# A change to a kernel

A Trainium2 kernel in Tile. Each change is traced through the code before it is run; then its result is given, and at the end why.

## The inputs

From the reference program:

~~~python
kernel_name = 'mk_adj_resnorm_d4_adj_256_9939f9'
~~~

The reference program's inputs, by name, type and shape:

~~~text
x: float32 [3327, 256]
adj: int32 [3327, 3327]
L0_gnn_Wq: float32 [128, 256]
L0_gnn_Wk: float32 [128, 256]
L1_gnn_W: float32 [256, 256]
L1_gnn_a: float32 [512, 1]
L2_gnn_Wq: float32 [256, 256]
L2_gnn_bq: float32 [256]
L2_gnn_Wk: float32 [256, 256]
L2_gnn_bk: float32 [256]
L2_gnn_Wv: float32 [256, 256]
L2_gnn_bv: float32 [256]
L3_gnn_W0: float32 [256, 256]
L3_gnn_W1: float32 [256, 256]
L3_gnn_a1: float32 [512, 1]
L3_gnn_W2: float32 [256, 256]
L3_gnn_a2: float32 [512, 1]
L3_gnn_W3: float32 [256, 256]
L3_gnn_a3: float32 [512, 1]
~~~

## The kernel

This version passes the check below. Lines that stand in the diff are not repeated here, as marked.

~~~python
from collections import deque
from contextlib import ExitStack
import concourse.bass as bass
import concourse.tile as tile
from concourse import bass_isa, mybir
from concourse._compat import with_exitstack
from concourse.masks import make_identity
F32 = mybir.dt.float32
I32 = mybir.dt.int32
U8 = mybir.dt.uint8
AF = mybir.ActivationFunctionType
ALU = mybir.AluOpType
AX = mybir.AxisListType
PSUM = bass.MemoryType.PSUM
DRAM = bass.MemoryType.DRAM
# ... lines 16 to 21 stand in the diff
LN_EPS = 1e-5
COS_EPS = 1e-4
TINY = 1e-37
MAGIC = 1597463007.0
@with_exitstack
def gnn_stack(ctx: ExitStack, tc: tile.TileContext, a: dict, N: int, out: bass.AP):
    nc = tc.nc
    NT = (N + P - 1) // P
    NP = NT * P
    NB = (NP + CH - 1) // CH
    LASTP = N - (NT - 1) * P
    assert LASTP == P - 1
    def bw(b):
        return min(CH, NP - b * CH)
    def tiles_of(b):
        return range(4 * b, min(4 * b + 4, NT))
    const = ctx.enter_context(tc.tile_pool(name="const", bufs=1))
    big = ctx.enter_context(tc.tile_pool(name="big", bufs=1))
    wts = ctx.enter_context(tc.tile_pool(name="wts", bufs=1))
    cols = ctx.enter_context(tc.tile_pool(name="cols", bufs=2))
    mpool = ctx.enter_context(tc.tile_pool(name="mpool", bufs=2))
    work = ctx.enter_context(tc.tile_pool(name="work", bufs=2))
    dram = ctx.enter_context(tc.tile_pool(name="dram", bufs=1, space=DRAM))
    ps_o = ctx.enter_context(tc.tile_pool(name="ps_o", bufs=5, space=PSUM))
    ps_b = ctx.enter_context(tc.tile_pool(name="ps_b", bufs=3, space=PSUM))
    def bank(name):
        return ps_b.tile([P, CH], F32, tag="pb", name=name)
    ident = const.tile([P, P], F32, name="ident")
    make_identity(nc, ident)
    ones = const.tile([P, P], F32, name="ones")
    nc.vector.memset(ones, 1.0)
    ispad = ident[:, P - 1 : P]
    notpad = const.tile([P, 1], F32, name="notpad")
    nc.vector.tensor_scalar(
        notpad, ispad, -1.0, 1.0, ALU.mult, ALU.add
    )
    V = [
        [big.tile([P, D + 1], F32, name=f"v{i}_{t}") for t in range(NT)]
        for i in range(2)
# ... lines 61 to 67 stand in the diff
        return t
    def load_w(name, pool=wts, tag=None):
        src = a[name].rearrange("(h p) n -> p h n", p=P)
        return load("w_" + name, [P, 2, a[name].shape[1]], src, pool, tag)
    w = {}
    def rsqrt(dst, v, n):
        g = cols.tile([P, n], I32, tag="rs_g", name="rs_g")
        nc.vector.tensor_scalar(g, v.bitcast(I32), -0.5, MAGIC, ALU.mult, ALU.add)
        y = g.bitcast(F32)
        vh = cols.tile([P, n], F32, tag="rs_v", name="rs_v")
        nc.vector.tensor_scalar(vh, v, -0.5, None, ALU.mult)
        for k in range(3):
            q = cols.tile([P, n], F32, tag="rs_q", name="rs_q")
            nc.vector.tensor_tensor(q, y, y, ALU.mult)
            nc.vector.tensor_tensor(q, q, vh, ALU.mult)
            z = dst if k == 2 else cols.tile([P, n], F32, tag="rs_y", name="rs_y")
# ... lines 84 to 90 stand in the diff
                nc.tensor.matmul(
                    pr[:, s * D : (s + 1) * D],
                    ac[:, h, s : s + 1].to_broadcast([P, P]),
                    wt[:, h, :],
                    start=(h == 0),
                    stop=(h == 1),
                )
# ... lines 98 to 106 stand in the diff
        wk = load_w("l2_wk", wts, "scratch2")
        bq = load("bq", [P, 2], a["l2_bq"])
        w["v"] = load_w("l2_wvt")
# ... lines 110 to 115 stand in the diff
                nc.tensor.matmul(
                    pg[:, f * D : (f + 1) * D],
                    wq[:, h, f * P : (f + 1) * P],
                    wk[:, h, :],
                    start=(h == 0),
                    stop=(h == 1),
# ... lines 122 to 127 stand in the diff
                nc.tensor.matmul(
                    pu[:, f : f + 1],
                    wk[:, h, f * P : (f + 1) * P],
                    bq[:, h : h + 1],
                    start=(h == 0),
                    stop=(h == 1),
                )
        u = wts.tile([P, 2], F32, tag="u", name="u")
        nc.scalar.copy(u, pu[:, :2])
        w["G"], w["u"] = G, u
# ... lines 138 to 143 stand in the diff
                nc.tensor.matmul(
                    pw[:, f * D : (f + 1) * D],
                    w0t[:, h, f * P : (f + 1) * P],
                    w1[:, h, :],
                    start=(h == 0),
                    stop=(h == 1),
# ... lines 150 to 155 stand in the diff
                nc.tensor.matmul(
                    pw[:, f * D : (f + 1) * D],
                    w1[:, h, f * P : (f + 1) * P],
                    w0t[:, h, :],
                    start=(h == 0),
                    stop=(h == 1),
# ... lines 162 to 173 stand in the diff
        xT = work.tile([P, 2, CH], F32, tag="x4k", name="xT", bufs=2)
        nc.sync.dma_start(
            xT[:, :, :wd],
            a["xT"].rearrange("(h p) n -> p h n", p=P)[:, :, g * CH : g * CH + wd],
        )
        xTs[g] = xT
    def load_x(g):
        for t in tiles_of(g):
            nc.sync.dma_start(V[0][t][:, :D], a["x"][t * P : (t + 1) * P, :])
    def prep0(g):
        wd = bw(g)
        xT = xTs[g]
        ts_ = tiles_of(g)
        ss = cols.tile([P, 2, 4], F32, tag="ss", name="ss")
        if len(ts_) < 4:
            nc.vector.memset(ss, 1.0)
        qks = []
        for k, t in enumerate(ts_):
            pm = bank("pqk")
            for h in range(2):
                nc.tensor.matmul(
                    pm[:, : 2 * H],
                    xT[:, h, k * P : (k + 1) * P],
                    w["qk"][:, h, :],
                    start=(h == 0),
# ... lines 199 to 232 stand in the diff
    masks = {}
    def new_mask(b):
        return mpool.tile([P, NT * CH], U8, tag="mask", name="mask")
    def mask(b, j, n=1):
        wd = bw(b)
        return masks[b][:, j * wd : (j + n) * wd]
    def fetch_mask(b):
        m = new_mask(b)
        nc.sync.dma_start(m[:, : NT * bw(b)], mask_d[b])
# ... lines 242 to 248 stand in the diff
        nc.sync.dma_start(st[:, : 2 * wd], src[:, j * wd : (j + 2) * wd])
        stages[b, j] = st
    def take_adj(b, j):
        wd = bw(b)
        st = stages.pop((b, j))[:, : 2 * wd]
        nc.vector.tensor_scalar(mask(b, j, 2), st, 0, None, ALU.is_gt)
        if j == 0:
            adj_sum[b] = work.tile([P, 2 * CH], I32, tag="acc", name="acc", bufs=1)
            nc.scalar.copy(adj_sum[b][:, : 2 * wd], st)
        else:
            acc = adj_sum[b][:, : 2 * wd]
            nc.vector.tensor_tensor(acc, acc, st, ALU.add)
    anyadj = {}
# ... lines 262 to 268 stand in the diff
        n = len(tiles_of(b))
        pa = bank("pasum")
        for k in range(n):
            nc.tensor.matmul(
                pa[:, k : k + 1],
                af[:, k * P : (k + 1) * P],
                ones[:, :1],
                start=True,
                stop=True,
            )
        am = cols.tile([P, 4], F32, tag="am0", name="am0")
        nc.vector.tensor_scalar(am[:, :n], pa[:, :n], 0.0, 0.5, ALU.is_gt, ALU.mult)
# ... lines 281 to 287 stand in the diff
        return e
    def weights0(b, j):
# ... lines 290 to 297 stand in the diff
            FT[j // 4][:, 0, (j % 4) * P : (j % 4 + 1) * P],
            FT[b][:, 1, :wd],
            start=True,
            stop=True,
        )
        t_ = work.tile([P, CH], F32, tag="a", name="ex", bufs=3)
        nc.scalar.activation(t_[:, :wd], ps[:, :wd], AF.Exp)
        return masked(b, j, t_)
    gq = {}
    def block2(b):
        wd = bw(b)
        g = work.tile([P, 2, CH], F32, tag="x4k", name="gT", bufs=2)
        for o in range(2):
            pm = bank("pgq")
            for h in range(2):
                nc.tensor.matmul(
                    pm[:, :wd],
                    w["G"][:, h, o * P : (o + 1) * P],
                    FT[b][:, h, :wd],
                    start=(h == 0),
                    stop=(h == 1),
                )
            nc.scalar.activation(
                g[:, o, :wd], pm[:, :wd], AF.Identity, bias=w["u"][:, o : o + 1]
            )
            yield
        gm = cols.tile([P, 2], F32, tag="gm", name="gm")
        nc.vector.tensor_reduce(
            gm, g[:, :, :wd], AX.X, ALU.max, apply_absolute_value=True
        )
        nc.vector.tensor_tensor(gm, gm, gm, ALU.mult)
        g1 = cols.tile([P, 1], F32, tag="g1", name="g1")
        nc.vector.tensor_tensor(g1, gm[:, 0:1], gm[:, 1:2], ALU.add)
        yield
        pn = bank("pn")
        nc.tensor.matmul(pn[:, :1], ones, g1, start=True, stop=True)
        yield
        n2 = cols.tile([P, 1], F32, tag="n2", name="n2")
        nc.vector.tensor_scalar(n2, pn[:, :1], TINY, None, ALU.max)
        off = cols.tile([P, 1], F32, tag="off", name="off")
        rsqrt(off, n2, 1)
        nc.vector.tensor_tensor(off, off, n2, ALU.mult)
        nc.vector.tensor_scalar(off, off, -1.0, 80.0, ALU.mult, ALU.add)
        nc.vector.tensor_scalar(off, off, 0.0, None, ALU.min)
        gq[b] = g, off
    def weights2(b, j):
        wd = bw(b)
        g, off = gq[b]
        ps = bank("ps")
        for h in range(2):
            nc.tensor.matmul(
                ps[:, :wd],
                FT[j // 4][:, h, (j % 4) * P : (j % 4 + 1) * P],
                g[:, h, :wd],
                start=(h == 0),
                stop=(h == 1),
            )
        t_ = work.tile([P, CH], F32, tag="a", name="ex", bufs=3)
        nc.scalar.activation(
            t_[:, :wd], ps[:, :wd], AF.Exp, bias=off, scale=1.0 / D**0.5
        )
        return masked(b, j, t_)
    class Gat:
        def __init__(self, key):
            self.row = w["row_" + key]
            self.sd = cols.tile([P, 2, NT], F32, tag="sd", name="sd")
            self.th = cols.tile([P, NT], F32, tag="th", name="th")
            self.rh = cols.tile([P, NT], F32, tag="rh", name="rh")
            self.nrh = cols.tile([P, NT], F32, tag="nrh", name="nrh")
            self.u = {}
        def scores(self, t, x):
            for i in range(2):
                jk = work.tile([P, D], F32, tag="ejunk", name="ejunk", bufs=2)
                nc.vector.tensor_tensor_reduce(
                    jk,
                    x,
                    self.row[:, i, :],
                    1.0,
                    0.0,
                    ALU.mult,
                    ALU.add,
                    self.sd[:, i, t : t + 1],
                )
        def shift(self, n):
            mx = cols.tile([P, 2], F32, tag="mx", name="mx")
            nc.vector.tensor_reduce(mx, self.sd[:, :, :n], AX.X, ALU.max)
            am = cols.tile([P, 2], F32, tag="am", name="am")
            nc.gpsimd.partition_all_reduce(am, mx, P, bass_isa.ReduceOp.max)
            self.nd = cols.tile([P, 1], F32, tag="nd", name="nd")
            self.nc = cols.tile([P, 1], F32, tag="ncs", name="ncs")
            self.ub = cols.tile([P, 1], F32, tag="ub", name="ub")
            nc.vector.tensor_scalar(self.nd, am[:, 1:2], -BETA, None, ALU.mult)
            nc.vector.tensor_tensor(self.nc, am[:, 0:1], am[:, 1:2], ALU.add)
            nc.vector.tensor_scalar(
                self.nc, self.nc, -BETA, 60.0, ALU.mult, ALU.add
            )
            nc.vector.tensor_scalar(self.nc, self.nc, 0.0, None, ALU.min)
            nc.vector.tensor_tensor(self.ub, self.nc, self.nd, ALU.subtract)
        def keys(self, lo, hi):
            d = self.sd[:, 1, lo:hi]
            nc.scalar.activation(self.th[:, lo:hi], d, AF.Exp, bias=self.nd)
            nc.scalar.activation(
                self.rh[:, lo:hi], d, AF.Exp, bias=self.nc, scale=ALPHA
            )
            nc.vector.tensor_scalar(
                self.nrh[:, lo:hi], self.rh[:, lo:hi], -1.0, None, ALU.mult
            )
        def block(self, b):
            wd = bw(b)
            pb = bank("pbc")
            for k, t in enumerate(tiles_of(b)):
                nc.tensor.transpose(
                    pb[:, k * P : (k + 1) * P],
                    self.sd[:, 0, t : t + 1].to_broadcast([P, P]),
                    ident,
                )
            u = work.tile([P, CH], F32, tag="u", name="u", bufs=2)
            nc.scalar.activation(
                u[:, :wd], pb[:, :wd], AF.Exp, bias=self.ub, scale=BETA
            )
            self.u[b] = u
        def weights(self, b, j):
            wd = bw(b)
            t_ = work.tile([P, CH], F32, tag="a", name="re", bufs=3)
            nc.scalar.activation(
                t_[:, :wd],
                self.u[b][:, :wd],
                AF.Relu,
# ... lines 426 to 432 stand in the diff
                self.rh[:, j : j + 1],
                mask(b, j),
                ALU.add,
                ALU.mult,
            )
            return e
    class Sum:
        def __init__(self):
            self.acc = cols.tile([P, D], F32, tag="xsum", name="xsum")
# ... lines 442 to 483 stand in the diff
                nc.vector.tensor_scalar(
                    z_[:, k : k + 1], pos[k][:, D : D + 1], TINY, None, ALU.max
                )
# ... lines 487 to 511 stand in the diff
                    pl[:, k * P : (k + 1) * P],
# ... lines 513 to 604 stand in the diff
                    for k, t in enumerate(ts_):
                        nc.tensor.transpose(
                            pt[:, k * P : (k + 1) * P],
# ... lines 608 to 615 stand in the diff
                L.gat_next.keys(ts_[0], NT)
        elif b == NB - 2 and L.gat_next is not None:
            L.gat_next.shift(ts_[-1] + 1)
# ... lines 619 to 632 stand in the diff
    ]
    for i in range(2):
# ... lines 635 to 643 stand in the diff
                next(pending[0])
                return
            except StopIteration:
                pending.popleft()
    def ahead(L, b):
        if L.is_gat:
            L.gat.block(b)
# ... lines 651 to 732 stand in the diff
def kernel(**inputs):
    import numpy as np
    import concourse.bacc as bacc
    from concourse.bass_utils import run_bass_kernel_spmd
    g = {k: np.asarray(v) for k, v in inputs.items()}
    N = g["x"].shape[0]
    NT = (N + P - 1) // P
    NP = NT * P
    x = np.zeros((NP, D), np.float32)
    x[:N] = g["x"]
    adj = np.zeros((NP, NP), np.int32)
    adj[:N, :N] = g["adj"].T
    nf = NP // CH
    def blocks(cols, n, wd):
        return cols.reshape(NT, P, n, wd).transpose(2, 1, 0, 3).reshape(n, P, NT * wd)
    def acol(v):
        return np.asarray(v).reshape(2, 2, P).transpose(2, 1, 0)
    arrays = {
        "x": x,
        "xT": x.T,
        "adj_a": blocks(adj[:, : nf * CH], nf, CH),
        "adj_z": blocks(adj[:, nf * CH :], 1, NP - nf * CH)[0],
        "l0_wqk": np.concatenate([g["L0_gnn_Wq"].T, g["L0_gnn_Wk"].T], axis=1),
        "l1_w": g["L1_gnn_W"],
        "l1_wt": g["L1_gnn_W"].T,
        "a_1": acol(g["L1_gnn_a"]),
        "l2_wq": g["L2_gnn_Wq"],
        "l2_wk": g["L2_gnn_Wk"],
        "l2_wvt": g["L2_gnn_Wv"].T,
        "l2_bq": g["L2_gnn_bq"].reshape(2, P).T,
        "l2_bv": g["L2_gnn_bv"],
        "l3_w0t": g["L3_gnn_W0"].T,
        "l3_w1": g["L3_gnn_W1"],
        "a_3a": acol(g["L3_gnn_a1"]),
        "l3_w2": g["L3_gnn_W2"],
        "l3_w2t": g["L3_gnn_W2"].T,
        "a_3b": acol(g["L3_gnn_a2"]),
        "l3_w3": g["L3_gnn_W3"],
        "l3_w3t": g["L3_gnn_W3"].T,
        "a_3c": acol(g["L3_gnn_a3"]),
    }
    arrays = {"in_" + k: np.ascontiguousarray(v) for k, v in arrays.items()}
    nc = bacc.Bacc("TRN2", target_bir_lowering=False, num_devices=1)
    aps = {
        k[3:]: nc.dram_tensor(
            k, v.shape, mybir.dt.from_np(v.dtype), kind="ExternalInput"
        ).ap()
        for k, v in arrays.items()
    }
    o = nc.dram_tensor("out_x", g["x"].shape, F32, kind="ExternalOutput").ap()
    with tile.TileContext(nc) as tc:
        gnn_stack(tc, aps, N, o)
    r = run_bass_kernel_spmd(nc, [arrays], core_ids=[0])
    return r.results[0]["out_x"]
~~~

## The check

Each version is built for the chip and then run in the instruction-level simulator with its race detector on. The run must end, and the outputs must be finite and agree with the reference within bounds. A version can fail by a data race, a semaphore race, a deadlock, NaN or inf, wrong values, a read of memory that it has not written, or a refusal by the build. The simulator fills memory that was never written with NaN and refuses most reads of bytes that still belong to an earlier tile. Tile gives a tile its slot at its first write; tiles of one tag take their slots in the order in which the code first writes them, while other ready work may be reordered; a deadlock over slots is found when the kernel is built. The race detector takes semaphore waits and drains, with what follows from them, as order. Queue order serves between TensorE's matmuls and transposes, except in the row-tile case below; on another engine it does not order a compute instruction's write after an earlier compute instruction's read, whatever the distance. It also counts as data races, when nothing orders them, two engines on one PSUM bank and 32-partition quadrant, reads included; two matmuls from different row tiles of one tiling mode into one bank and quadrant; and two Pool instructions in which different Q7 cores both read or both write the same 16 partitions, the cores being counted from each operand's start partition. A wait on an engine's compute instruction covers its earlier compute instructions. Most reads of SBUF or PSUM bytes last written under another tensor's name are refused, padding included.

## Change 1, to the kernel above

~~~diff
--- before.py
+++ after.py
@@ -16,6 +16,7 @@
 P = 128
 D = 256
 H = 128
+LA = 2
 CH = 512
 ALPHA = 0.01
 BETA = 1.0 - ALPHA
@@ -61,7 +62,10 @@
     ]
     FT = [big.tile([P, 2, CH], F32, name=f"ft{g}") for g in range(NB)]
     mask_d = [dram.tile([P, NT * bw(b)], U8, name=f"mask_d{b}") for b in range(NB)]
-    x3_d = [dram.tile([P, D], F32, name=f"x3_d{t}") for t in range(NT)]
+    x_d = {
+        k: [dram.tile([P, D], F32, name=f"x{k}_d{t}") for t in range(NT)]
+        for k in ("2", "3c")
+    }
     def load(name, shape, src, pool=wts, tag=None):
         t = pool.tile(shape, F32, tag=tag or name, name=name)
         nc.sync.dma_start(t, src)
@@ -84,7 +88,7 @@
             nc.vector.scalar_tensor_tensor(z, q, 1.5, y, ALU.add, ALU.mult)
             y = z
     def gat_rows(key, wt):
-        ac = load("a_" + key, [P, 2, 2], a["a_" + key])
+        ac = w["a_" + key]
         pr = bank("pr")
         for s in range(2):
             for h in range(2):
@@ -98,9 +102,13 @@
         r = wts.tile([P, 2, D], F32, tag="row_" + key, name="row_" + key)
         nc.scalar.copy(r.rearrange("p s d -> p (s d)"), pr)
         w["row_" + key] = r
+    def load_a(key):
+        w["a_" + key] = load("a_" + key, [P, 2, 2], a["a_" + key])
     def setup1():
         w["1"] = load_w("l1_w")
         wt = load_w("l1_wt", wts, "scratch0")
+        load_a("1")
+        yield
         gat_rows("1", wt)
     def setup2():
         wq = load_w("l2_wq", wts, "scratch1")
@@ -110,6 +118,7 @@
         bv = wts.tile([P, D], F32, tag="bv", name="bv")
         nc.sync.dma_start(bv, a["l2_bv"].partition_broadcast(P))
         w["bv"] = bv
+        yield
         pg = bank("pg")
         for f in range(2):
             for h in range(2):
@@ -122,6 +131,7 @@
                 )
         G = wts.tile([P, 2, D], F32, tag="G", name="G")
         nc.scalar.copy(G.rearrange("p s d -> p (s d)"), pg)
+        yield
         pu = bank("pu")
         for f in range(2):
             for h in range(2):
@@ -138,6 +148,8 @@
     def setup3a():
         w0t = load_w("l3_w0t", wts, "scratch1")
         w1 = load_w("l3_w1", wts, "scratch2")
+        load_a("3a")
+        yield
         pw = bank("pw")
         for f in range(2):
             for h in range(2):
@@ -150,6 +162,8 @@
                 )
         w01 = wts.tile([P, 2, D], F32, tag="w01", name="w01")
         nc.scalar.copy(w01.rearrange("p s d -> p (s d)"), pw)
+        w["3a"] = w01
+        yield
         pw = bank("pwt")
         for f in range(2):
             for h in range(2):
@@ -162,12 +176,18 @@
                 )
         w01t = wts.tile([P, 2, D], F32, tag="scratch0", name="w01t")
         nc.scalar.copy(w01t.rearrange("p s d -> p (s d)"), pw)
-        w["3a"] = w01
+        yield
         gat_rows("3a", w01t)
     def setup3(key, n):
         w[key] = load_w(f"l3_w{n}")
         wt = load_w(f"l3_w{n}t", wts, "scratch1")
+        load_a(key)
+        yield
         gat_rows(key, wt)
+    def setups():
+        for g in (setup1(), setup2(), setup3a(), setup3("3b", 2), setup3("3c", 3)):
+            yield from g
+            yield
     xTs = {}
     def load_xT(g):
         wd = bw(g)
@@ -199,34 +219,41 @@
                     stop=(h == 1),
                 )
             qk = work.tile([P, 2 * H], F32, tag="qk", name="qk", bufs=5)
-            nc.vector.tensor_copy(qk, pm[:, : 2 * H])
-            sq = work.tile([P, H], F32, tag="sq0", name="sq0", bufs=1)
-            nc.scalar.activation(
-                sq, pm[:, :H], AF.Square, accum_out=ss[:, 0, k : k + 1]
-            )
-            s = qk[:, H:]
-            jk = work.tile([P, H], F32, tag="sq1", name="sq1", bufs=1)
-            nc.vector.tensor_tensor_reduce(
-                jk, s, s, 1.0, 0.0, ALU.mult, ALU.add, ss[:, 1, k : k + 1]
-            )
+            if g == 1:
+                nc.scalar.copy(qk, pm[:, : 2 * H])
+            else:
+                nc.vector.tensor_copy(qk, pm[:, : 2 * H])
+            for i in range(2):
+                s = qk[:, i * H : (i + 1) * H]
+                c = ss[:, i, k : k + 1]
+                jk = work.tile([P, H], F32, tag=f"sq{i}", name=f"sq{i}", bufs=1)
+                if g == 0 and i == 1:
+                    nc.vector.tensor_tensor_reduce(
+                        jk, s, s, 1.0, 0.0, ALU.mult, ALU.add, c
+                    )
+                else:
+                    nc.scalar.activation(jk, s, AF.Square, accum_out=c)
             qks.append(qk)
         yield
         sf = ss.rearrange("p i k -> p (i k)")
         nc.vector.tensor_scalar(sf, sf, COS_EPS * COS_EPS, None, ALU.max)
         rn = cols.tile([P, 8], F32, tag="rn", name="rn")
         rsqrt(rn, sf, 8)
-        yield
-        for i in (1, 0):
-            pt = bank("pqkT")
-            for k, t in enumerate(ts_):
+        for k in range(len(ts_)):
+            for i in (1, 0):
                 s = qks[k][:, i * H : (i + 1) * H]
                 c = rn[:, 4 * i + k : 4 * i + k + 1]
                 if i == 0:
                     nc.scalar.mul(s, s, c)
                 else:
                     nc.vector.tensor_scalar(s, s, c, None, ALU.mult)
+        yield
+        for i in (1, 0):
+            pt = bank("pqkT")
+            for k, t in enumerate(ts_):
+                s = qks[k][:, i * H : (i + 1) * H]
                 nc.tensor.transpose(pt[:, k * P : (k + 1) * P], s, ident)
-            if i == 1:
+            if i == 1 and g == 0:
                 nc.vector.tensor_copy(FT[g][:, i, :wd], pt[:, :wd])
             else:
                 nc.scalar.copy(FT[g][:, i, :wd], pt[:, :wd])
@@ -242,7 +269,11 @@
         return m
     adj_sum = {}
     stages = {}
-    def load_adj(b, j):
+    adj_order = deque((b, j) for b in range(NB) for j in range(0, NT, 2))
+    def load_adj():
+        if not adj_order:
+            return
+        b, j = adj_order.popleft()
         wd = bw(b)
         st = work.tile([P, 2 * CH], I32, tag="stage", name="stage", bufs=3)
         src = a["adj_a"][b] if wd == CH else a["adj_z"]
@@ -262,7 +293,7 @@
     def sum_adj(b):
         wd = bw(b)
         acc = adj_sum.pop(b)
-        af = work.tile([P, CH], F32, tag="e", name="af", bufs=4)
+        af = work.tile([P, CH], F32, tag="e", name="af", bufs=5)
         nc.vector.tensor_tensor(
             af[:, :wd], acc[:, :wd], acc[:, wd : 2 * wd], ALU.add
         )
@@ -281,7 +312,7 @@
         anyadj[b] = am
     def masked(b, j, t_):
         wd = bw(b)
-        e = work.tile([P, CH], F32, tag="e", name="e", bufs=4)
+        e = work.tile([P, CH], F32, tag="e", name="e", bufs=5)
         nc.vector.scalar_tensor_tensor(
             e[:, :wd], t_[:, :wd], 0.0, mask(b, j), ALU.add, ALU.mult
         )
@@ -290,8 +321,7 @@
         wd = bw(b)
         if j % 2 == 0:
             take_adj(b, j)
-            if j + 4 < NT:
-                load_adj(b, j + 4)
+            load_adj()
         ps = bank("ps")
         nc.tensor.matmul(
             ps[:, :wd],
@@ -426,7 +456,7 @@
                 bias=self.nrh[:, j : j + 1],
                 scale=self.th[:, j : j + 1],
             )
-            e = work.tile([P, CH], F32, tag="e", name="e", bufs=4)
+            e = work.tile([P, CH], F32, tag="e", name="e", bufs=5)
             nc.vector.scalar_tensor_tensor(
                 e[:, :wd],
                 t_[:, :wd],
@@ -442,42 +472,30 @@
             nc.gpsimd.memset(self.acc, 0.0)
         def add(self, t, x):
             r = LASTP if t == NT - 1 else P
-            nc.gpsimd.tensor_tensor(self.acc[:r], self.acc[:r], x[:r], ALU.add)
+            nc.vector.tensor_tensor(self.acc[:r], self.acc[:r], x[:r], ALU.add)
         def close(self, v):
             pm = bank("pmean")
             nc.tensor.matmul(pm[:, :D], ones, self.acc, start=True, stop=True)
             row = work.tile([P, D], F32, tag="mrow", name="mrow", bufs=1)
             nc.scalar.mul(row, pm[:, :D], 1.0 / N)
             nc.sync.dma_start(v[P - 1 : P, :D], row[P - 1 : P, :])
-    def layernorm(ys, dsts):
-        n = len(ys)
-        st = cols.tile([P, 4, 2], F32, tag="st", name="st")
-        for k, y in enumerate(ys):
-            bn = cols.tile([P, nc.vector.BN_STATS_DIM], F32, tag="bn", name="bn")
-            nc.vector.bn_stats(bn, y)
-            nc.vector.bn_aggr(st[:, k, :], bn)
-        yield
-        v = cols.tile([P, 4], F32, tag="var", name="var")
-        nc.vector.tensor_scalar(v[:, :n], st[:, :n, 1], LN_EPS, None, ALU.add)
-        r = cols.tile([P, 4], F32, tag="rstd", name="rstd")
-        rsqrt(r[:, :n], v[:, :n], n)
-        yield
-        for k, y in enumerate(ys):
-            nc.vector.tensor_scalar(
-                dsts[k], y, st[:, k, 0:1], r[:, k : k + 1], ALU.subtract, ALU.mult
-            )
-    def elu_parts(src):
-        e = work.tile([P, D], F32, tag="elu_e", name="elu_e", bufs=2)
-        nc.vector.tensor_scalar(e, src, 0.0, None, ALU.min)
-        nc.scalar.activation(e, e, AF.Exp)
-        return e
     def finish(L, b, pos):
         cur, nxt = V[L.i % 2], V[(L.i + 1) % 2]
         ts_ = list(tiles_of(b))
+        n = len(ts_)
+        wd = bw(b)
+        st = cols.tile([P, 4, 2], F32, tag="st", name="st")
         ys = []
+        def stats(k):
+            bn = cols.tile([P, nc.vector.BN_STATS_DIM], F32, tag="bn", name="bn")
+            nc.vector.bn_stats(bn, ys[k])
+            nc.vector.bn_aggr(st[:, k, :], bn)
+        def follow(ks, vals):
+            for k in ks:
+                L.sum.add(ts_[k], vals[k])
+                if L.gat_next is not None:
+                    L.gat_next.scores(ts_[k], vals[k])
         if L.key == "0":
-            wd = bw(b)
-            n = len(ts_)
             am = anyadj.pop(b)[:, :n]
             z_ = cols.tile([P, 4], F32, tag="zc", name="zc")
             for k in range(n):
@@ -487,25 +505,25 @@
             c1 = cols.tile([P, 4], F32, tag="c1", name="c1")
             nc.vector.reciprocal(c1[:, :n], z_[:, :n])
             nc.vector.tensor_tensor(c1[:, :n], c1[:, :n], am, ALU.mult)
-            ys = []
             for k in range(n):
                 y = work.tile([P, D], F32, tag="y", name="y", bufs=6)
                 nc.scalar.mul(y, pos[k][:, :D], c1[:, k : k + 1])
                 ys.append(y)
             yield
+            z0 = cols.tile([P, 4], F32, tag="z0", name="z0")
+            nc.vector.tensor_scalar(z0[:, :n], z_[:, :n], 0.1, None, ALU.is_lt)
+            if b == NB - 1:
+                nc.vector.tensor_tensor(
+                    z0[:, n - 1 : n], z0[:, n - 1 : n], notpad, ALU.mult
+                )
             c2 = cols.tile([P, 4], F32, tag="c2", name="c2")
             nc.vector.tensor_scalar(c2[:, :n], am, -1.0, 2.0, ALU.mult, ALU.add)
             for k, t in enumerate(ts_):
                 nc.vector.scalar_tensor_tensor(
                     ys[k], cur[t][:, :D], c2[:, k : k + 1], ys[k], ALU.mult, ALU.add
                 )
-            z0 = cols.tile([P, 4], F32, tag="z0", name="z0")
-            nc.vector.tensor_scalar(z0[:, :n], z_[:, :n], 0.1, None, ALU.is_lt)
-            if b == NB - 1:
-                nc.vector.tensor_tensor(
-                    z0[:, n - 1 : n], z0[:, n - 1 : n], notpad, ALU.mult
-                )
-            yield
+                if k % 2:
+                    yield
             pl = bank("plone")
             for k in range(n):
                 nc.tensor.transpose(
@@ -513,92 +531,117 @@
                     z0[:, k : k + 1].to_broadcast([P, P]),
                     ident,
                 )
+            for k in range(n):
+                stats(k)
+                if k % 2:
+                    yield
             q = P - 32
             m = mask(b, NT - 1)[q:]
             nc.vector.scalar_tensor_tensor(
                 m, pl[q:, :wd], ispad[q:], m, ALU.mult, ALU.add
             )
             nc.sync.dma_start(mask_d[b], masks[b][:, : NT * wd])
-            yield
         else:
             p4 = work.tile([P, 4, D], F32, tag="stage", name="p4", bufs=3)
-            ps_ = [p4[:, k, :] for k in range(4)]
             for k, t in enumerate(ts_):
                 ri = cols.tile([P, 1], F32, tag="ri", name="ri", bufs=4)
                 nc.vector.tensor_scalar(
                     ri, pos[k][:, D : D + 1], TINY, None, ALU.max
                 )
                 nc.vector.reciprocal(ri, ri)
-                nc.scalar.mul(ps_[k], pos[k][:, :D], ri)
-            if L.key == "3c":
+                nc.scalar.mul(p4[:, k, :], pos[k][:, :D], ri)
+            if L.key in x_d:
                 x4 = work.tile([P, 4, D], F32, tag="stage", name="x4", bufs=3)
                 xr = [x4[:, k, :] for k in range(4)]
                 for k, t in enumerate(ts_):
-                    nc.sync.dma_start(xr[k], x3_d[t])
+                    nc.sync.dma_start(xr[k], x_d[L.key][t])
             else:
                 xr = [cur[t][:, :D] for t in ts_]
             yield
-            for k, t in enumerate(ts_):
+            es, pTs = {}, {}
+            def turned(k):
                 pt = bank("ppT")
                 for h in range(2):
                     nc.tensor.transpose(
-                        pt[:, h * P : (h + 1) * P], ps_[k][:, h * P : (h + 1) * P], ident
+                        pt[:, h * P : (h + 1) * P], p4[:, k, h * P : (h + 1) * P], ident
                     )
                 pT = work.tile([P, 2, P], F32, tag="pT", name="pT", bufs=2)
                 nc.vector.tensor_copy(pT.rearrange("p h n -> p (h n)"), pt[:, :D])
-                yield
-                pm = bank("pproj")
-                for h in range(2):
-                    nc.tensor.matmul(
-                        pm[:, :D],
-                        pT[:, h, :],
-                        w[L.w][:, h, :],
-                        start=(h == 0),
-                        stop=(h == 1),
-                    )
-                yield
-                src = pm[:, :D]
+                pTs[k] = pT
+            def projected(k):
                 if L.key == "2":
-                    tb = work.tile([P, D], F32, tag="z", name="tb", bufs=2)
-                    nc.vector.tensor_tensor(tb, src, w["bv"], ALU.add)
-                    src = tb
-                e = elu_parts(src)
+                    src = p4[:, k, :]
+                else:
+                    pm = bank("pproj")
+                    pT = pTs.pop(k)
+                    for h in range(2):
+                        nc.tensor.matmul(
+                            pm[:, :D],
+                            pT[:, h, :],
+                            w[L.w][:, h, :],
+                            start=(h == 0),
+                            stop=(h == 1),
+                        )
+                    src = pm[:, :D]
+                e = work.tile([P, D], F32, tag="elu_e", name="elu_e", bufs=2)
+                nc.vector.tensor_scalar(e, src, 0.0, None, ALU.min)
+                nc.scalar.activation(e, e, AF.Exp)
                 if L.hidden:
-                    z = work.tile([P, D], F32, tag="z", name="z", bufs=2)
-                    nc.vector.tensor_scalar(z, src, 0.0, None, ALU.max)
-                    x = nxt[t][:, :D]
-                    nc.vector.scalar_tensor_tensor(x, e, -1.0, z, ALU.add, ALU.add)
-                    L.sum.add(t, x)
-                    L.gat_next.scores(t, x)
+                    y = work.tile([P, D], F32, tag="y", name="z", bufs=6)
+                    nc.vector.tensor_scalar(y, src, 0.0, None, ALU.max)
                 else:
                     y = work.tile([P, D], F32, tag="y", name="y", bufs=6)
                     nc.vector.scalar_tensor_tensor(
                         y, src, 0.0, xr[k], ALU.max, ALU.add
                     )
-                    nc.vector.scalar_tensor_tensor(y, e, -1.0, y, ALU.add, ALU.add)
-                    ys.append(y)
+                es[k] = e
+                ys.append(y)
+            def activated(k):
+                e, y = es.pop(k), ys[k]
+                x = nxt[ts_[k]][:, :D] if L.hidden else y
+                nc.vector.scalar_tensor_tensor(x, e, -1.0, y, ALU.add, ALU.add)
+                if L.hidden:
+                    follow([k], {k: x})
+                else:
+                    stats(k)
+            for p in range(n + 2):
+                if p >= 2:
+                    activated(p - 2)
+                if 1 <= p <= n:
+                    projected(p - 1)
+                if p < n and L.key != "2":
+                    turned(p)
                 yield
         if not L.hidden:
-            if L.key == "3c":
+            v = cols.tile([P, 4], F32, tag="var", name="var")
+            nc.vector.tensor_scalar(v[:, :n], st[:, :n, 1], LN_EPS, None, ALU.add)
+            r = cols.tile([P, 4], F32, tag="rstd", name="rstd")
+            rsqrt(r[:, :n], v[:, :n], n)
+            yield
+            if L.key in ("1", "3c"):
                 o4 = work.tile([P, 4, D], F32, tag="stage", name="o4", bufs=3)
-                dsts = [o4[:, k, :] for k in range(len(ts_))]
+                dsts = [o4[:, k, :] for k in range(n)]
             else:
                 dsts = [nxt[t][:, :D] for t in ts_]
-            yield from layernorm(ys, dsts)
+            for k, t in enumerate(ts_):
+                nc.vector.tensor_scalar(
+                    dsts[k],
+                    ys[k],
+                    st[:, k, 0:1],
+                    r[:, k : k + 1],
+                    ALU.subtract,
+                    ALU.mult,
+                )
+                if L.key == "3c":
+                    q = LASTP if t == NT - 1 else P
+                    nc.sync.dma_start(out[t * P : t * P + q, :], dsts[k][:q])
+                elif L.key in ("1", "2"):
+                    nc.sync.dma_start(x_d["2" if L.key == "1" else "3c"][t], dsts[k])
+                if k == 1:
+                    yield
             if L.key == "3c":
-                for k, t in enumerate(ts_):
-                    r = LASTP if t == NT - 1 else P
-                    nc.sync.dma_start(out[t * P : t * P + r, :], dsts[k][:r])
                 return
             yield
-            for k, t in enumerate(ts_):
-                L.sum.add(t, dsts[k])
-                if L.gat_next is not None:
-                    L.gat_next.scores(t, dsts[k])
-                if L.key == "2":
-                    nc.sync.dma_start(x3_d[t], dsts[k])
-                if k % 2:
-                    yield
             if L.key == "1":
                 for h in range(2):
                     pt = bank("pxT")
@@ -608,8 +651,25 @@
                             dsts[k][:, h * P : (h + 1) * P],
                             ident,
                         )
-                    nc.scalar.copy(FT[b][:, h, : bw(b)], pt[:, : bw(b)])
-                    yield
+                    nc.scalar.copy(FT[b][:, h, :wd], pt[:, :wd])
+                yield
+                for k, t in enumerate(ts_):
+                    pm = bank("pv")
+                    for h in range(2):
+                        nc.tensor.matmul(
+                            pm[:, :D],
+                            FT[b][:, h, k * P : (k + 1) * P],
+                            w["v"][:, h, :],
+                            start=(h == 0),
+                            stop=(h == 1),
+                        )
+                    nc.vector.tensor_tensor(nxt[t][:, :D], pm[:, :D], w["bv"], ALU.add)
+                    if k % 2:
+                        yield
+                dsts = [nxt[t][:, :D] for t in ts_]
+            for k in range(0, n, 2):
+                follow((k, k + 1), dsts)
+                yield
         if b == NB - 1:
             L.sum.close(nxt[NT - 1])
             if L.gat_next is not None:
@@ -619,14 +679,14 @@
             yield
             L.gat_next.keys(0, ts_[-1] + 1)
     class Layer:
-        def __init__(self, i, key, gat=False, hidden=False, w_=None):
+        def __init__(self, i, key, gat=False, hidden=False):
             self.i, self.key, self.is_gat, self.hidden = i, key, gat, hidden
-            self.w = w_ or key
+            self.w = key
             self.gat = self.gat_next = self.sum = None
     layers = [
         Layer(0, "0"),
         Layer(1, "1", gat=True),
-        Layer(2, "2", w_="v"),
+        Layer(2, "2"),
         Layer(3, "3a", gat=True, hidden=True),
         Layer(4, "3b", gat=True, hidden=True),
         Layer(5, "3c", gat=True),
@@ -635,9 +695,6 @@
         for t in range(NT):
             nc.gpsimd.memset(V[i][t][:, D : D + 1], 1.0)
     pending = deque()
-    setups = deque(
-        [setup1, setup2, setup3a, lambda: setup3("3b", 2), lambda: setup3("3c", 3)]
-    )
     def advance():
         while pending:
             try:
@@ -651,82 +708,103 @@
             yield
         elif L.key == "2":
             yield from block2(b)
+    steps = [(L, b, j) for L in layers for b in range(NB) for j in range(NT)]
+    made = deque()
+    def make(s):
+        if s >= len(steps):
+            return
+        L, b, j = steps[s]
+        if L.is_gat:
+            made.append(L.gat.weights(b, j))
+        else:
+            made.append((weights0 if L.key == "0" else weights2)(b, j))
     w["qk"] = load_w("l0_wqk")
     load_xT(0)
-    load_adj(0, 0)
+    load_xT(1)
+    load_adj()
     load_x(0)
-    load_xT(1)
-    load_adj(0, 2)
+    load_adj()
     masks[0] = new_mask(0)
-    first = [prep0(g) for g in range(NB)]
-    next(first[0])
-    for _ in first[0]:
-        pass
-    next(first[1])
-    for L in layers:
+    prep = [prep0(0), prep0(1)]
+    next(prep[0])
+    next(prep[1])
+    next(prep[0])
+    next(prep[0], None)
+    for s in range(LA):
+        make(s)
+    prep.pop(0)
+    setup = setups()
+    pre = iter(())
+    for s, (L, b, j) in enumerate(steps):
         last = L.key == "3c"
-        for b in range(NB):
+        first = L.key == "0" and b == 0
+        if j == 0:
             pos = [
                 ps_o.tile([P, D + 1], F32, tag="po", name="po") for _ in tiles_of(b)
             ]
-            for j in range(NT):
-                if L.is_gat:
-                    e = L.gat.weights(b, j)
-                else:
-                    e = (weights0 if L.key == "0" else weights2)(b, j)
-                if L.key == "0" and b == 0:
-                    g = j // 4 + 1
-                    if g < NB:
-                        if j % 4 == 0:
-                            load_x(g)
-                            if g + 1 < NB:
-                                load_xT(g + 1)
-                            next(first[g])
-                        elif j % 4 == 1:
-                            for _ in first[g]:
-                                pass
-                        elif j % 4 == 2 and g + 1 < NB:
-                            next(first[g + 1])
-                if L.key == "0" and j == NT - 1:
-                    sum_adj(b)
-                for k in range(len(pos)):
-                    nc.tensor.matmul(
-                        pos[k],
-                        e[:, k * P : (k + 1) * P],
-                        V[L.i % 2][j],
-                        start=(j == 0),
-                        stop=(j == NT - 1),
-                    )
+        if first:
+            g = (j + 4) // 4
+            if g < NB:
+                if j % 4 == 0 and g > 1:
+                    next(prep[0])
+                elif j % 4 == 0:
+                    load_x(1)
+                    load_xT(2)
+                    next(prep[0])
+                    next(prep[0], None)
+                    prep[0] = prep0(2)
+                elif j % 4 == 1 and g > 1:
+                    next(prep[0], None)
+                    prep[0] = prep0(g + 1) if g + 1 < NB else None
+                elif j % 4 == 2 and g + 1 < NB:
+                    load_x(g + 1)
+                    if g + 2 < NB:
+                        load_xT(g + 2)
+                    next(prep[0])
+        make(s + LA)
+        for k in range(len(pos)):
+            nc.tensor.matmul(
+                pos[k],
+                made[0][:, k * P : (k + 1) * P],
+                V[L.i % 2][j],
+                start=(j == 0),
+                stop=(j == NT - 1),
+            )
+        made.popleft()
+        if L.key == "0" and j == NT - 1 - LA:
+            sum_adj(b)
+        advance()
+        if L.key == "0" and b < NB - 1:
+            if j == 8:
+                masks[b + 1] = new_mask(b + 1)
+        elif j == 8 and not (last and b == NB - 1):
+            nb = (b + 1) % NB
+            masks[nb] = fetch_mask(nb)
+        if L.key == "0" and b >= 1 and j % 3 == 1:
+            next(setup, None)
+        nl, nb = (L, b + 1)
+        if nb == NB:
+            nl, nb = (None if last else layers[L.i + 1]), 0
+        start = 14 if nl is not None and nl.key == "2" else 20
+        if j == 20:
+            while pending:
                 advance()
-                if L.key == "0" and b < NB - 1:
-                    if j == 8:
-                        masks[b + 1] = new_mask(b + 1)
-                    if j in (22, 24):
-                        load_adj(b + 1, j - 22)
-                elif j == 8 and not (last and b == NB - 1):
-                    nb = (b + 1) % NB
-                    masks[nb] = fetch_mask(nb)
-                if L.key == "0" and b >= 1 and j in (4, 14) and setups:
-                    setups.popleft()()
-                nl, nb = (L, b + 1) if b + 1 < NB else (None if last else layers[L.i + 1], 0)
-                start = 14 if nl is not None and nl.key == "2" else 22
-                if j == 22:
-                    while pending:
-                        advance()
-                if j == start and nl is not None and nl.key != "0":
-                    pre = ahead(nl, nb)
-                if j >= start and nl is not None and nl.key != "0":
-                    next(pre, None)
+        if nl is not None and nl.key != "0":
+            if j == start:
+                pre = ahead(nl, nb)
+            if j >= start:
+                next(pre, None)
+        if j == NT - 1:
             if b == 0 and not last:
                 nl = layers[L.i + 1]
                 L.sum = Sum()
-                while setups and "row_" + nl.key not in w and nl.is_gat:
-                    setups.popleft()()
                 if nl.is_gat:
+                    if nl.key == "1":
+                        while "row_1" not in w:
+                            next(setup)
                     nl.gat = Gat(nl.key)
                     L.gat_next = nl.gat
-            gen = finish(L, b, pos)
-            pending.append(gen)
+            pending.append(finish(L, b, pos))
             advance()
     while pending:
         advance()
~~~

### Trace

1. The hunks in order.
 - Constant `LA = 2`.
 - `x3_d` becomes `x_d` with keys "2" and "3c" (DRAM tiles).
 - `gat_rows` reads `w["a_"+key]`, filled by `load_a`. The setups become generators chained by `setups()` (tags scratch0/1/2, row_*, PSUM tag pb).
 - `prep0`: for g == 1 `qk` is copied by ScalarE, the squares read `qk`, and scaling moves before the second yield (tags qk, sq0, sq1, ss, rn, pb).
 - `load_adj` draws from `adj_order` (tag stage, 3 slots). Tag e grows from 4 to 5.
 - `Sum.add` moves to VectorE.
 - `finish` is rewritten (tags st, y, stage, pT, elu_e, pb). Layer "1" now stores `x @ Wv + bv` in `nxt` and x in `x_d["2"]`.
 - The driver becomes one loop over `steps`, with `make(s + LA)`, `made`, and `prep` started for both groups up front.

2. Sizes. The old driver used j up to 24, so NT exceeds 24, and `tiles_of(0)` and `tiles_of(1)` have four tiles each. NT = 26 fits `LASTP == P - 1` and the "z" block, which gives NB = 7 with a last block of two tiles. The middle counts below use it. The first trips need only NT ≥ 8.

3. Setups. Could a row be missing when `Gat` is built? At layer 0, b = 0, j = 25 the loop `while "row_1" not in w: next(setup)` runs twice: loads, then `gat_rows("1", wt)`. The rest gets `j % 3 == 1` in six blocks, 54 calls against about 13 yields. The scratch tags, one slot each, are reused only after their last reader in program order. This closes.

4. Stages. Does `take_adj` find its key? Two loads precede `make(0)`, and every even j takes one and loads one, so the queue stays two ahead. Three slots suffice. `sum_adj(b)` runs at j = 23, after `make` of (b, 25) and before `make` of (b+1, 0) at j = 24, so the single slot of acc is read out in time.

5. Masks. `new_mask(b+1)` or `fetch_mask` comes at j = 8. For a block of four tiles, layer 0's `finish` reaches `nc.sync.dma_start(mask_d[b], ...)` in its sixth segment: one at step 25, the rest at j = 0 to 4. The two mask slots are therefore free in time, and `mask_d` is written before it is fetched.

6. Opening calls. `next(prep[0])` runs the first part of `prep0(0)`: four `pm = bank("pqk")` and four `qk = work.tile(..., tag="qk", ..., bufs=5)`. Call them pm0..pm3 and qk0..qk3. It stops at the first yield, before the transposes. `next(prep[1])` then runs the first part of `prep0(1)`: pm4..pm7 and qk4..qk7. Only afterwards does `next(prep[0])` scale qk0..qk3, and `next(prep[0], None)` transpose them.

7. Are five slots of qk enough for that order? qk0..qk3 take four and qk4 the fifth. The first write of qk5, `nc.scalar.copy(qk, pm[:, : 2 * H])` for g == 1, needs the slot of qk0. The last readers of qk0 are `nc.tensor.transpose(pt[:, k * P : (k + 1) * P], s, ident)` with k = 0, for i = 1 and i = 0, in the last part of `prep0(0)`. That release comes later in the program than qk5.

8. Can the scheduler move those transposes ahead of qk5's write? Their data allows it: the scaling needs only `rn` of group 0, whose `ss` uses one of two slots. Their destination is `pt = bank("pqkT")`, tag pb in `ps_b` with `bufs=3`, and first writes of one tag keep code order: pm0..pm7, then pqkT for i = 1, then for i = 0. pm4 is freed by the copy to qk4. pm5, pm6 and pm7 then fill all three banks:
 - pm5 is freed only by the copy into qk5;
 - pm6 only by the copy into qk6;
 - pm7 only by the copy into qk7.
 The pqkT of i = 1 needs the bank of one of these, and none can be freed.

9. The chain is a circle: the copy into qk5 needs the slot of qk0; that slot needs the transposes of qk0; those need a bank; the bank needs the copy out of pm5, pm6 or pm7; the first of these is the copy into qk5. Does any other reader free a bank early? The squares now read `qk`, not `pm`, so the copy is the only reader of pm5. The old driver ran `for _ in first[0]: pass` before `next(first[1])`, so at most four qk tiles were live, which is what `bufs=5` covered. The `bufs=5` line is unchanged context in the diff.

10. Later groups. At j = 0, `prep[0]` is `prep0(1)`, and it is finished before `prep0(2)` starts at j = 2. Group g + 1 likewise starts at j % 4 == 2, after the previous one ended at j % 4 == 1. The overlap exists only in the opening calls.

11. `finish`. Could the four `po` tiles of the next block collide with the last ones? Segment one reads all of `pos` at step 25, before the next block's matmuls. p4, x4 and o4 take at most three stage slots, and `while pending` at j = 20 drains a finish before the next begins. The keys for the next layer that step 24's `make` reads exist before it.

12. Layer "2". `p4` holds attention over `xW + bv`. The weights sum to one after the division, so the bias comes through once. `x_d["2"]` is written in layer "1" before it is read in layer "2". `block2` starts at j = 14 and ends at j = 18, before `make` at j = 24. On engines: `Sum.add` on VectorE uses SBUF operands, and `nxt` is written from one PSUM input plus `w["bv"]` in SBUF, within the Trainium skill's PSUM page limit of one PSUM tensor input per VectorE instruction.

13. Weighing. The remaining places close on the printed lines. The circle of steps 7 to 9 stands on every schedule, since both tags keep their order and eight qk tiles face five slots with all three banks held. It would be met while the kernel is built, before any value or race is seen. The forecast is a slot deadlock.

Verdict before the run: it deadlocks (chance of passing: 4 in 100).

### Result

The version deadlocked.

~~~text
DeadlockException: Deadlock detected!
Tile xsum_6626 (needed by I-6627, InstMemset from kernel.py::472) is waiting for a slot of tag 'xsum' (without tag= or offset=, a tile's tag is its name) of pool 'cols' (bufs=2); all of that tag's slots are held by xsum_1165, xsum_4002.
Tile qk_325 (needed by I-326, InstTensorCopy from kernel.py::223) is waiting for a slot of tag 'qk' (without tag= or offset=, a tile's tag is its name) of pool 'work' (bufs=5); all of that tag's slots are held by qk_279, qk_288, qk_297, qk_306, qk_316.
Tile pqkT_377 (needed by I-378, InstMatmult from kernel.py::255) is waiting for a slot of tag 'pb' of pool 'ps_b' (bufs=3); all of that tag's slots are held by pqk_322, pqk_331, pqk_340.
Tile xT_615 (needed by I-616, InstDMACopy from kernel.py::195) is waiting for a slot of tag 'x4k' of pool 'work' (bufs=2); all of that tag's slots are held by xT_414, xT_484.
Tile acc_1141 (needed by I-1142, InstTensorCopy from kernel.py::288) is waiting for a slot of tag 'acc' (without tag= or offset=, a tile's tag is its name) of pool 'work' (bufs=1); all of that tag's slots are held by acc_390.
Tile stage_1207 (needed by I-1208, InstDMACopy from kernel.py::280) is waiting for a slot of tag 'stage' (without tag= or offset=, a tile's tag is its name) of pool 'work' (bufs=3); all of that tag's slots are held by stage_1077, stage_1109, stage_1143.
Tile w_l3_w0t_1436 (needed by I-1437, InstDMACopy from kernel.py::71) is waiting for a slot of tag 'scratch1' of pool 'wts' (bufs=1); all of that tag's slots are held by w_l2_wq_1237.
Tile w_l3_w1_1438 (needed by I-1439, InstDMACopy from kernel.py::71) is waiting for a slot of tag 'scratch2' of pool 'wts' (bufs=1); all of that tag's slots are held by w_l2_wk_1239.
If the tiles on a line above must be live at the same time, raise bufs= for their tag or give some of them another tag.
  line 861, in kernel: with tile.TileContext(nc) as tc:
~~~

## Trying a fix

Steps 7 to 9 found it: `qk_325`, the sixth qk tile, meets five slots, and `pqkT_377` waits on `pqk_322`, `pqk_331` and `pqk_340`, the banks of pm5 to pm7. The other waits likely follow. A sixth slot frees pm5's bank. Tag y has six equal-sized slots, unused until `finish`.

~~~diff
--- before.py
+++ after.py
@@ -219,5 +219,5 @@
                     stop=(h == 1),
                 )
-            qk = work.tile([P, 2 * H], F32, tag="qk", name="qk", bufs=5)
+            qk = work.tile([P, 2 * H], F32, tag="y", name="qk", bufs=6)
             if g == 1:
                 nc.scalar.copy(qk, pm[:, : 2 * H])
~~~

With qk5 placed, pm5's bank serves both pqkT tiles in turn while pm6 and pm7 wait; their copies then get the slots of qk0 and qk1. The first y of `finish` comes at j = 25, after the last group's transposes at j = 21, so the shared tag closes no new circle. Space shrinks by 5 KiB per partition. The risk is a second fault in the rewritten `finish` that the deadlock hid. Chance of passing: 83 in 100.

The patched version passed the check.

The run confirms that six slots under `tag="y"` break the circle, and no second fault showed; the patched version was not run on a chip. The patch cures the fault and keeps the opening overlap, though qk6 and qk7 still wait for group 0's transposes. The qk tiles now share slots with the tiles y and z of `finish`. The j = 25 and j = 21 rest on step 2's guessed NT.

## Why change 1 failed

The rule that decides the case stands in the check: a tile gets its slot at its first write, and tiles of one tag are first written in code order. So pqkT cannot pass group 1's pm tiles in the queue for a bank.

Before the change, `for _ in first[0]: pass` finished group 0 before `next(first[1])`, so group 0's pqkT tiles stood ahead of group 1's pm tiles in that queue, and the transposes that release its qk slots could get their banks.

On a chip. The build stops while the instructions are being ordered, so no program exists and nothing reaches a chip.

The trace in hindsight. The forecast was right. Steps 6 to 9 decided it, and they hold. Step 2's "NT = 26" is a guess from the old driver's j of 24, and steps 3, 4, 5, 11 and 12 count with it; the circle does not need it. The result settles that the scheduler found no way round. The patched version keeps the lines that steps 3 to 5 and 10 to 12 closed, and passed.

To carry over. When a change starts a second generator before the first has released its tiles, count the live tiles of each tag over both, and check whether the instructions that would release them need a slot or PSUM bank queued behind the ones that wait.
